# A change to a kernel

A Trainium2 kernel in raw Bass. Each change is traced through the code before it is run; then its result is given, and at the end why.

## The inputs

From the reference program:

~~~python
kernel_name = 'mk_decoder_postln_d1_seqx_r4_7a6b06'
~~~

The reference program's inputs, by name, type and shape:

~~~text
x: float32 [16, 256, 512]
ctx_2048: float32 [16, 256, 512]
L0_attn_Wq: float32 [512, 512]
L0_attn_Wk: float32 [512, 512]
L0_attn_Wv: float32 [512, 512]
L0_attn_Wo: float32 [512, 512]
L0_attn_lambda_q1: float32 [16]
L0_attn_lambda_k1: float32 [16]
L0_attn_lambda_q2: float32 [16]
L0_attn_lambda_k2: float32 [16]
L0_attn_subln_weight: float32 [32]
L0_xattn_Wq: float32 [256, 256]
L0_xattn_bq: float32 [256]
L0_xattn_Wk: float32 [256, 256]
L0_xattn_bk: float32 [256]
L0_xattn_Wv: float32 [256, 256]
L0_xattn_bv: float32 [256]
L0_xattn_Wo: float32 [256, 256]
L0_xattn_bo: float32 [256]
L0_ffn_W_up: float32 [2048, 512]
L0_ffn_W_gate: float32 [2048, 512]
L0_ffn_W_down: float32 [512, 2048]
~~~

## The kernel

This version passes the check below. Parts that the changes do not touch are left out, as marked.

~~~python
from contextlib import ExitStack
import concourse.bass as bass
from concourse import mybir
f32, f16, f8 = mybir.dt.float32, mybir.dt.float16, mybir.dt.float8e4
ALU, ACT, AX = mybir.AluOpType, mybir.ActivationFunctionType, mybir.AxisListType
P = 128
NB, T, D = 16, 256, 512
TB, KB = T // P, D // P
HEADS = 16
HD = D // HEADS // 2
NM = 2 * HEADS
CH = T
HC = CH // HEADS
E = 2048
EB = E // P
EPS = 1e-5
Q_EPS = 1e-8
LAMBDA_INIT = 0.8 - 0.6 * 2.718281828459045 ** (-0.3 * 12)
SCALE = HD ** -0.5
W_UP = 256.0
P_SHIFT = 32.0
ROWS_A = 96
ROWS_B = 98
GROUPS = 8
GCOLS = 1024
CHUNK = 1024
A_ITEMS = {1: NM // GROUPS, 2: HEADS * KB // GROUPS}
CHUNKS = {1: NM // 2, 2: HEADS * 2}
PER_GROUP = {s: CHUNKS[s] // GROUPS for s in (1, 2)}
LOOK = {1: 2, 2: 2}
NG = 4
N32, NPH = 4, 4
AV_LAG = 3
D_PARTS = 4
def product_of(s):
    return {"QK": ("QKP", *s[1:], 1), "VV": ("VVP", *s[1:], 1), "OP2": ("OP2P", 0, 1),
            "UG": ("UGP", *s[1:], 1)}.get(s[0], (s[0] + "P", *s[1:]))
def batch_order():
    o, slot_b, state = [], {}, {"last": 1, "held": None}
    def put(shift, *steps):
        for s in steps:
            if s[0] == "S" or s[0] in B_PRODUCTS and s[2:] != (1,):
                slot = 1 - (state["last"] if state["held"] is None else state["held"])
                slot_b[s[:2] if s[0] in TWO_PARTS else s] = state["last"] = slot
                if s[0] in TWO_PARTS:
                    state["held"] = slot
            if s[0] in ("UG", "LN2"):
                state["held"] = None
            o.append((shift, s))
    def up_gate(e):
        put(-1, ("UG", e), *([("UL", e - 1)] if e >= 1 else []))
    def up_gate_product(e):
        put(-1, ("UGP", e, 0), ("UGP", e, 1))
    def attention(st, extra):
        n, per = CHUNKS[st], PER_GROUP[st]
        share = A_ITEMS[st] // per
        late = {}
        lag = AV_LAG + 2
        for c in range(n + lag):
            last = c - n
            if st == 2 and last >= 0:
                break
            g = c // per + LOOK[st]
            if c < n:
                put(0, ("S", st, c))
            if st == 1 and c == 0:
                put(-1, ("CAST", 2, CHUNKS[2] - 1), ("SUB", 2, CHUNKS[2] - 1))
            put(0, *late.pop(c, []))
            if c < n and g < GROUPS:
                at = g * A_ITEMS[st] + (c % per) * share
                put(0, *[("A", st, at + i) for i in range(share)])
                if c % per == per - 1:
                    put(0, ("TM", st, g))
                    late.setdefault(c + 1, []).append(("T", st, g))
            if 1 <= c <= n:
                put(0, ("CAST", st, c - 1), ("SUB", st, c - 1))
            if st == 1 and c < AV_LAG:
                put(-1, ("AV", 2, CHUNKS[2] - AV_LAG + c))
                if c == AV_LAG - 1:
                    put(-1, ("AVE", 2, CHUNKS[2] // 4 - 1))
            for shift, step in extra.get(c, []):
                put(shift, step)
            done = c - AV_LAG
            if 0 <= done < n:
                put(0, ("AV", st, done))
                if st == 1:
                    put(0, ("AVE", 1, done))
                    if done % 4 == 3:
                        late.setdefault(c + 1, []).append(("R1", done // 4))
                        late.setdefault(c + 2, []).append(("R1N", done // 4))
                elif done % 4 == 3:
                    put(0, ("AVE", 2, done // 4))
                    if done % 16 == 15:
                        late.setdefault(c + 1, []).append(("R2", done // 16))
    first, second = {}, {}
    def at(table, c, shift, *steps):
        table.setdefault(c, []).extend((shift, s) for s in steps)
    at(first, 0, 0, ("QKD", 1))
    at(first, 3, -1, ("R2", 1))
    at(first, 3, 0, ("V2P", 0))
    at(first, 4, -1, ("OTP",), ("OT",))
    at(first, 4, 0, ("V2", 0), ("V2P", 1))
    at(first, 5, -1, ("OP2P", 0, 0))
    at(first, 6, -1, ("OP2P", 0, 1), ("LN2",))
    at(first, 6, 0, ("V2", 1))
    at(first, 7, 0, ("K2P", 0))
    at(first, 7, -1, ("LN2N",))
    at(first, 8, 0, ("LOADX",), ("K2", 0))
    at(first, 8, -1, ("FTP",))
    at(first, 9, 0, ("K2P", 1))
    at(first, 9, -1, ("FT",))
    at(first, 10, 0, ("K2", 1))
    at(first, 10, -1, ("UGP", 0, 0))
    at(first, 11, -1, ("UGP", 0, 1))
    at(first, 12, -1, ("UG", 0))
    at(first, 13, -1, ("UGP", 1, 0))
    at(first, 14, -1, ("UGP", 1, 1))
    at(first, 15, -1, ("UG", 1), ("UL", 0))
    at(first, 19, -1, ("UGP", 2, 0), ("UGP", 2, 1))
    at(first, 20, -1, ("UG", 2), ("UL", 1))
    at(second, 0, 1, ("XT",))
    for p in range(D_PARTS):
        at(second, p, -1, ("DN", 0, p))
        at(second, 17 + p, -1, ("DN", 1, p))
    at(second, 4, -1, ("FV", 0))
    at(second, 19, -1, ("FN", 0))
    at(second, 21, -1, ("FV", 1), ("FN", 1))
    at(second, 3, 1, ("XS",), ("XC",))
    at(second, 6, 1, ("CS",))
    for j in range(KB):
        at(second, 5 + 3 * j, 1, ("QKP", j, 0))
        at(second, 6 + 3 * j, 1, ("QKP", j, 1))
        at(second, 7 + 3 * j, 1, ("QK", j))
    for tb in range(TB):
        at(second, 22 + 3 * tb, 1, ("VVP", tb, 0))
        at(second, 23 + 3 * tb, 1, ("VVP", tb, 1))
        at(second, 24 + 3 * tb, 1, ("VV", tb))
    at(second, 17, 1, ("QKD", 0))
    for g in range(LOOK[1]):
        for k in range(2):
            at(second, 24 + 2 * g + k, 1, *[("A", 1, g * A_ITEMS[1] + 2 * k + i) for i in range(2)])
        at(second, 25 + 2 * g, 1, ("TM", 1, g))
        at(second, 26 + 2 * g, 1, ("T", 1, g))
    attention(1, first)
    put(0, ("ATP",), ("AT",))
    put(-1, ("UGP", 3, 0))
    put(0, ("OPP",))
    put(-1, ("UGP", 3, 1))
    put(0, ("LN1",))
    up_gate(3)
    up_gate_product(4)
    put(0, ("LN1N",), ("X1",))
    up_gate(4)
    put(-1, ("UGP", 5, 0))
    put(0, ("Q2P",))
    put(-1, ("UGP", 5, 1))
    put(0, ("Q2",))
    up_gate(5)
    up_gate_product(6)
    up_gate(6)
    up_gate_product(7)
    put(0, *[("A", 2, i) for i in range(A_ITEMS[2])])
    put(0, ("TM", 2, 0), ("T", 2, 0))
    up_gate(7)
    put(-1, ("UL", EB // 2 - 1))
    for g in range(1, LOOK[2]):
        put(0, *[("A", 2, g * A_ITEMS[2] + i) for i in range(A_ITEMS[2])])
        put(0, ("TM", 2, g), ("T", 2, g))
    attention(2, second)
    return o, slot_b
B_PRODUCTS = ("ATP", "OPP", "Q2P", "OTP", "OP2P", "FTP", "UGP")
TWO_PARTS = ("OP2P", "UGP")
ORDER, SLOT_B = batch_order()
SHIFT = {s: shift for shift, s in ORDER}
assert len(SHIFT) == len(ORDER)
OWN = [s for shift in (1, 0, -1) for sh, s in ORDER if sh == shift]
RING_B = list(SLOT_B)
RING_F = [s for _, s in ORDER if s[0] in ("QKP", "VVP", "DN") and s[2] == 0 or s[0] in ("V2P", "K2P")]
RING_A = [s for s in OWN if s[0] in ("A", "T")]
AV_RING = [s for s in OWN if s[0] == "AVE"]
SUMS = [("R1", q) for q in range(4)] + [("R2", h) for h in range(2)]
assert len(RING_A) % 2 == 0 and len(SUMS) % 2 == 0
LINKS = {"TM": 1, "R1": 6, "R2": 1, "LN1": 2, "LN2": 2, "UG": 1, "FV": 2}
def item_of(s):
    return s[:2] if s[0] in TWO_PARTS else s
def item_before(ring, slots, it, s):
    n, looped = ring.index(s), not isinstance(it, int)
    def shift_of(t):
        return SHIFT[t] if t in SHIFT else SHIFT[(*t, 0)]
    for back in range(3):
        for t in reversed(ring[:n] if back == 0 else ring):
            if slots is not None and slots[t] != slots[s]:
                continue
            if looped:
# ... lines 195 to 199 left out
def cast_on_act(st, c):
    return c < 10 if st == 1 else c % 4 != 1
def sub_on_pool(st, c):
    return c % 4 != 3 if c < (10 if st == 1 else 24) else c % 2 == 0
def sums_item(ave):
    _, st, i = ave
    return ("R1", i // 4) if st == 1 else ("R2", i // 4)
class Signal:
    def __init__(self, sem, keys, step=1, base=0):
        self.sem, self.step, self.keys, self.base = sem, step, list(keys), base
        self.place = {k: n + 1 for n, k in enumerate(self.keys)}
        assert len(self.place) == len(self.keys)
    def at(self, batch, key):
        return batch * (len(self.keys) * self.step) + (self.place[key] * self.step + self.base)
def decoder_kernel(nc, xT, x, ctx_in, wa, wx, w_ffn, sub_w, lam_in, b_qk, b_v, b_o, out):
    ctx = ExitStack()
    with ctx:
        def sb(name, shape, dt):
            return ctx.enter_context(nc.sbuf_tensor(name, shape, dt))
        def sem(name):
            return ctx.enter_context(nc.semaphore(name))
# ... lines 221 to 234 left out
        work = area_act[:, 7168:8192]
# ... lines 236 to 246 left out
        qk_h = sb("qk_h", [P, 2048], f16)
        qk_l = sb("qk_l", [P, 2048], f16)
        sums = sb("sums", [P, 2, 1056], f32)
        v1 = sb("v1", [P, TB * HEADS, 65], f16)
        v2 = sb("v2", [P, KB * HEADS, 33], f16)
# ... lines 252 to 259 left out
        bv_row = sb("bv_row", [P, CH], f32)
# ... lines 261 to 272 left out
        b_qk_sb = small[:, 8:12]
# ... lines 274 to 285 left out
        ps_a = ctx.enter_context(nc.psum_tensor("ps_a", [P, 2, 512], f32))
        ps_b = ctx.enter_context(nc.psum_tensor("ps_b", [P, 2, 1024], f32))
        ps_v = ctx.enter_context(nc.psum_tensor("ps_v", [P, 512], f32))
        ps_f = ctx.enter_context(nc.psum_tensor("ps_f", [P, 512], f32))
        slot_a = {s: n % 2 for n, s in enumerate(RING_A)}
        def bank_a(s):
            return ps_a[:, slot_a[s], :]
        def bank_b(s):
            return ps_b[:, SLOT_B[item_of(s)], :]
        def keys(*kinds):
            return [s for s in OWN if s[0] in kinds]
# ... lines 297 to 316 left out
        b_full = Signal(sem("b_full"), [("ATP",), ("OPP",), ("Q2P",), ("OTP",), ("OP2P", 0, 1)])
        proj_full = Signal(sem("proj_full"), [s for s in keys("QKP", "VVP") if s[2] == 1])
        ctx_full = Signal(sem("ctx_full"), keys("V2P", "K2P"))
# ... lines 320 to 329 left out
        ctx_hi = Signal(sem("ctx_hi"), keys("V2", "K2"))
        ctx_lo = Signal(sem("ctx_lo"), keys("V2", "K2"))
        ctx_value = Signal(sem("ctx_value"), keys("V2", "K2"))
        full_done = Signal(sem("full_done"), keys("Q2"))
# ... lines 334 to 341 left out
        attn_done = Signal(sem("attn_done"), keys("R1N", "R2"))
# ... lines 343 to 361 left out
        def cast_of(st, c):
            return (cast_act if cast_on_act(st, c) else cast_dve), ("CAST", st, c)
        def sub_of(st, c):
            return (sub_pool if sub_on_pool(st, c) else sub_dve), ("SUB", st, c)
        def b_release(item):
            taken = (item[0][:-1], *item[1:])
            return {"S": (exp_done, item), "OPP": (y_done, ("LN1",)), "OP2P": (y_done, ("LN2",)),
                    "Q2P": (full_done, taken), "FTP": (fx_lo, taken), "UGP": (hid_done, item[1:2] and item[1])}\
                .get(item[0], (lo_done, taken))
        def f_release(item):
            taken = (item[0][:-1], item[1])
            return {"DN": (fy_done, item[1]), "V2P": (ctx_value, taken), "K2P": (ctx_value, taken), "QKP": (qk_lo, taken)}\
                .get(item[0], (vv_lo, taken))
        def wait_last(eng, signal, batch, key):
            if not isinstance(batch, int) or batch > 0:
                eng.wait_ge(signal.sem, signal.at(batch - 1, key))
        def chunk_index(st, c):
            return c if st == 1 else CHUNKS[1] + c
        def chunk_before(st, c, n):
            i = chunk_index(st, c) - n
            if i < 0:
                i += len(chunks)
                return (chunks[i][1], chunks[i][2]), False
            return (chunks[i][1], chunks[i][2]), True
        def up_of(s):
            return bank_b(product_of(s)).rearrange("p (j w t) -> p j w t", j=2, w=2)[:, :, 0, :]
        def gate_of(s):
            return bank_b(product_of(s)).rearrange("p (j w t) -> p j w t", j=2, w=2)[:, :, 1, :]
        block = ctx.enter_context(nc.Block())
        def run(eng, step):
            def iteration(it):
                for shift, s in ORDER:
                    if not isinstance(it, int) or 0 <= it + shift < NB:
                        step(it + shift, s)
            iteration(-1)
            iteration(0)
            with eng.Fori(1, NB - 1) as it:
                iteration(it)
            iteration(NB - 1)
            iteration(NB)
        @block.sync
        def _(sp):
            sp.dma_start(raw[0], wa).then_inc(s_w[0], 16)
            sp.dma_start(raw[1][:, 0:2048], wx).then_inc(s_w[0], 16)
            sp.dma_start(sub_sb, sub_w).then_inc(s_const, 16)
            sp.dma_start(b_qk_sb, b_qk).then_inc(s_const, 16)
            sp.dma_start(b_o_sb, b_o).then_inc(s_const, 16)
            sp.dma_start(bv_row[:, :], b_v.partition_broadcast(P)).then_inc(s_const, 16)
            sp.dma_start(lam_sb[:, :], lam_in.partition_broadcast(P)).then_inc(s_const, 16)
            sp.dma_start(raw[2], w_ffn[2]).then_inc(s_w[3], 16)
# ... lines 412 to 415 left out
            sp.wait_ge(s_set, 5)
            def step(b, s):
                if s[0] == "XT":
                    if not isinstance(b, int) or b >= 2:
                        sp.wait_ge(hid_lo.sem, hid_lo.at(b - 2, EB // 2 - 1))
                    else:
                        wait_last(sp, x_lo, b, ("CS",))
                    sp.dma_start(stage.rearrange("p (k t) -> p k t", k=KB), xT[b, :, :, :]).then_inc(xt_in.sem, 16)
                elif s[0] == "XC":
                    sp.wait_ge(x_lo.sem, x_lo.at(b, ("XS",)))
                    sp.dma_start(stage.rearrange("p (k t) -> p k t", k=TB),
                                 ctx_in[b, :, :].rearrange("(k p) t -> p k t", p=P)).then_inc(ctx_loaded.sem, 16)
                elif s[0] == "LOADX":
                    wait_last(sp, norm_done, b, ("LN2",))
                    sp.dma_start(xr, x[b, :, :].rearrange("(k p) t -> p k t", p=P)).then_inc(x_in.sem, 16)
                elif s[0] == "QKD":
                    i = s[1]
                    if not isinstance(b, int) or b > 0:
                        wait_last(sp, scores_full, b, ("S", 2, (i + 1) * CHUNKS[2] // 2 - 1))
                    elif i == 0:
                        sp.wait_ge(s_set_pool, 7)
                    sp.wait_ge(qk_lo.sem, qk_lo.at(b, ("QK", 2 * i + 1)))
                    for which, op in ((0, q_op), (1, k_op)):
                        for r, half in enumerate((qk_h, qk_l, qk_h, qk_l) if which == 0 else (qk_h, qk_l, qk_l, qk_h)):
                            src = half[:, i * 1024:(i + 1) * 1024].rearrange("p (c w t) -> p c w t", c=2, w=2)
                            sp.dma_start(op[16 * r:16 * r + 16, i * 4096:(i + 1) * 4096], src[:, :, which, :])\
                                .then_inc(ops1_in[i].sem, 16)
                elif s[0] == "Q2":
                    for r, half in ((0, qk_h), (2, qk_h), (1, qk_l), (3, qk_l)):
                        if r == 0:
                            sp.wait_ge(hi_done.sem, hi_done.at(b, s))
                        elif r == 1:
                            sp.wait_ge(lo_done.sem, lo_done.at(b, s))
                        sp.dma_start(q_op[16 * r:16 * r + 16, :], half[:, 0:1024].rearrange("p (c t) -> p c t", c=2))\
                            .then_inc(ops2_in.sem, 16)
                elif s[0] == "AT":
                    sp.wait_ge(scores_full.sem, scores_full.at(b, ("S", 1, CHUNKS[1] - 1)))
                    sp.wait_ge(ctx_lo.sem, ctx_lo.at(b, ("K2", 1)))
                    for r, half in enumerate((qk_h, qk_l, qk_l, qk_h)):
                        sp.dma_start(k_op[16 * r:16 * r + 16, :], half[:, 1024:2048].rearrange("p (c t) -> p c t", c=2))\
                            .then_inc(ops2_in.sem, 16)
                elif s[0] == "T":
                    st, g = s[1], s[2]
                    sp.wait_ge(a_free.sem, a_free.at(b, s))
                    sp.dma_start(q_op[96:98, g * GCOLS:(g + 1) * GCOLS], mrow[:, g % NG, :])\
                        .then_inc(max_in[g % NG].sem, 16)
                elif s[0] == "FN":
                    tb = s[1]
                    sp.wait_ge(f_out.sem, f_out.at(b, tb))
                    sp.dma_start(out[b, tb * P:(tb + 1) * P, :], x2[:, tb, :]).then_inc(stored.sem, 16)
# ... lines 466 to 468 left out
        def _(pe):
# ... lines 470 to 474 left out
            def product(dst, lhs, rhs, blocks, n):
                for k in blocks:
                    (lh, ll), (rh, rl) = lhs(k), rhs(k)
                    for j, (a, c) in enumerate(((lh, rh), (lh, rl), (ll, rh))):
                        last = pe.matmul(dst, a, c, start=k == 0 and j == 0, stop=k == n - 1 and j == 2)
                return last
            def b_slot(b, s):
                before = item_before(RING_B, SLOT_B, b - SHIFT[s], item_of(s))
                if before:
                    signal, key = b_release(before[0])
                    pe.wait_ge(signal.sem, signal.at(before[1], key))
            def f_slot(b, s):
                before = item_before(RING_F, None, b - SHIFT[s], s)
                if before:
                    signal, key = f_release(before[0])
                    pe.wait_ge(signal.sem, signal.at(before[1], key))
            def a_slot(b, s):
                n = RING_A.index(s)
                if n >= 2:
                    pe.wait_ge(a_free.sem, a_free.at(b, RING_A[n - 2]))
                else:
                    wait_last(pe, a_free, b, RING_A[n - 2])
            def take_wait(dst):
                pe.matmul(dst, ident16[:, :], ident16[:, 0:1], start=True, stop=True)
            def step(b, s):
                kind = s[0]
                if (kind in B_PRODUCTS or kind == "S"):
# ... lines 502 to 504 left out
                if kind == "QKP":
                    j, w = s[1], s[2]
                    if w == 0:
                        f_slot(b, s)
                        if j == 0:
                            pe.wait_ge(x_lo.sem, x_lo.at(b, ("XS",)))
                    last = product(ps_f[:, w * T:(w + 1) * T],
                                   lambda k: (wa_h[:, w, k, j * P:(j + 1) * P], wa_l[:, w, k, j * P:(j + 1) * P]),
# ... lines 513 to 524 left out
                elif kind == "V2P":
                    f_slot(b, s)
                    if s[1] == 0:
                        pe.wait_ge(x_lo.sem, x_lo.at(b, ("CS",)))
                    for i in range(2):
                        tb = 2 * s[1] + i
                        last = product(ps_f[:, i * 256:(i + 1) * 256],
                                       lambda k: (ctx_h[:, k * D + tb * P:k * D + tb * P + P], ctx_l[:, k * D + tb * P:k * D + tb * P + P]),
                                       lambda k: (wx_h[:, 2, k, :], wx_l[:, 2, k, :]), range(TB), TB)
                    last.then_inc(ctx_full.sem, 1)
                elif kind == "K2P":
                    f_slot(b, s)
                    ob = s[1]
                    last = product(ps_f[:, :],
                                   lambda k: (wx_h[:, 1, k, ob * P:(ob + 1) * P], wx_l[:, 1, k, ob * P:(ob + 1) * P]),
                                   lambda k: (ctx_h[:, k * D:(k + 1) * D], ctx_l[:, k * D:(k + 1) * D]), range(TB), TB)
                    last.then_inc(ctx_full.sem, 1)
                elif kind in ("Q2P", "OP2P"):
                    w, src = (0, ("X1",)) if kind == "Q2P" else (3, ("OT",))
# ... lines 544 to 550 left out
                    if kind == "Q2P" or s[2] == 1:
                        last.then_inc(b_full.sem, 1)
                elif kind == "A":
                    st, i = s[1], s[2]
# ... lines 555 to 626 left out
                elif kind == "ATP":
                    pe.wait_ge(attn_done.sem, attn_done.at(b, ("R1N", 3)))
                    for cb in range(KB):
                        for tb in range(TB):
                            last = pe.transpose(dst[:, cb * T + tb * P:cb * T + tb * P + P],
                                                attn[:, tb * D + cb * P:tb * D + cb * P + P], ident[:, :])
                    last.then_inc(b_full.sem, 1)
                elif kind == "OPP":
                    pe.wait_ge(lo_done.sem, lo_done.at(b, ("AT",)))
                    pe.wait_ge(hi_done.sem, hi_done.at(b, ("AT",)))
                    for tb in range(TB):
                        last = product(dst[:, tb * 512:(tb + 1) * 512],
                                       lambda k: (act_h[:, k * T + tb * P:k * T + tb * P + P], act_l[:, k * T + tb * P:k * T + tb * P + P]),
                                       lambda k: (wa_h[:, 3, k, :], wa_l[:, 3, k, :]), range(KB), KB)
                    last.then_inc(b_full.sem, 1)
                elif kind == "OTP":
                    pe.wait_ge(attn_done.sem, attn_done.at(b, ("R2", 1)))
                    for cb in range(TB):
                        for tb in range(KB):
                            last = pe.transpose(dst[:, cb * D + tb * P:cb * D + tb * P + P],
                                                attn[:, tb * CH + cb * P:tb * CH + cb * P + P], ident[:, :])
                    last.then_inc(b_full.sem, 1)
                elif kind == "FTP":
                    pe.wait_ge(norm_done.sem, norm_done.at(b, ("LN2",)))
                    for k in range(KB):
                        for tb in range(TB):
# ... lines 653 to 655 left out
                elif kind == "UGP":
                    if s[1:] == (0, 0):
                        pe.wait_ge(fx_lo.sem, fx_lo.at(b, ("FT",)))
                        pe.wait_ge(fx_hi.sem, fx_hi.at(b, ("FT",)))
                    j = s[2]
                    if j == 0:
# ... lines 662 to 672 left out
                elif kind == "DN":
                    tb, p = s[1], s[2]
                    n = EB // D_PARTS
                    if p == 0:
                        f_slot(b, s)
                        if tb == 0:
                            pe.wait_ge(hid_hi.sem, hid_hi.at(b, EB // 2 - 1))
                            pe.wait_ge(hid_lo.sem, hid_lo.at(b, EB // 2 - 1))
                        take_wait(ps_f[:, 0:1])
                    for e in range(p * n, (p + 1) * n):
                        for half in (hid_h, hid_l):
# ... lines 684 to 690 left out
        def _(act):
# ... lines 692 to 703 left out
            def cast_chunk(eng, b, st, c):
                eng.wait_ge(exp_done.sem, exp_done.at(b, ("S", st, c)))
                before, same = chunk_before(st, c, NPH)
                if same:
                    eng.wait_ge(av_full.sem, av_full.at(b, ("AV", *before)))
                else:
                    wait_last(eng, av_full, b, ("AV", *before))
                i = chunk_index(st, c)
                return eng.activation(prob_hi[i % NPH], prob32[i % N32], ACT.Copy)
            def step(b, s):
                kind = s[0]
                if kind in ("XS", "CS"):
# ... lines 716 to 718 left out
                elif kind == "QK":
                    act.wait_ge(proj_full.sem, proj_full.at(b, product_of(s)))
                    if s[1] == 0:
                        wait_last(act, ops2_in, b, "x")
                    act.activation(qk_h[:, s[1] * 512:(s[1] + 1) * 512], ps_f[:, :], ACT.Copy, scale=1 / W_UP)\
                        .then_inc(x_hi.sem, 1)
                elif kind == "VV":
                    act.wait_ge(proj_full.sem, proj_full.at(b, product_of(s)))
                    act.activation(v1[:, s[1] * HEADS:(s[1] + 1) * HEADS, 32:64], ps_f[:, :].rearrange("p (h e) -> p h e", e=32),
                                   ACT.Copy, scale=1 / W_UP).then_inc(x_hi.sem, 1)
                elif kind in ("V2", "K2"):
                    j = s[1]
                    act.wait_ge(ctx_value.sem, ctx_value.at(b, s))
                    if s == ("K2", 0):
                        act.wait_ge(ops1_in[1].sem, ops1_in[1].at(b, "x"))
# ... lines 734 to 736 left out
                    else:
                        dst = qk_h[:, 1024 + j * 512:1536 + j * 512]
                    act.activation(dst, src, ACT.Copy).then_inc(ctx_hi.sem, 1)
                elif kind == "Q2":
                    act.wait_ge(full_done.sem, full_done.at(b, s))
                    act.activation(qk_h[:, 0:1024], work, ACT.Copy).then_inc(hi_done.sem, 1)
                elif kind in ("AT", "OT"):
                    act.wait_ge(b_full.sem, b_full.at(b, product_of(s)))
                    act.activation(act_h[:, :], bank_b(product_of(s)), ACT.Copy).then_inc(hi_done.sem, 1)
                elif kind == "X1":
                    act.wait_ge(norm_done.sem, norm_done.at(b, ("LN1",)))
# ... lines 748 to 774 left out
                elif s[0] == "FT":
                    act.wait_ge(f_full.sem, f_full.at(b, product_of(s)))
                    act.activation(fx_h[:, :], bank_b(product_of(s)), ACT.Copy).then_inc(fx_hi.sem, 1)
                elif s[0] == "UG":
                    e = s[1]
                    act.wait_ge(f_full.sem, f_full.at(b, product_of(s)))
                    if e >= 1:
                        act.wait_ge(hid_done.sem, hid_done.at(b, e - 1))
# ... lines 783 to 790 left out
        def _(pool):
# ... lines 792 to 801 left out
            pool.wait_ge(s_const, 80)
            pool.tensor_scalar(sub_s, sub_sb, W_UP * (1.0 - LAMBDA_INIT), None, ALU.mult).then_inc(s_set_pool, 1)
            pool.wait_ge(s_set, 5)
            pool.memset(q_op[64:96, :], 0.0).then_inc(s_set_pool, 1)
            pool.memset(k_op[64:96, :], 0.0).then_inc(s_set_pool, 1)
            pool.memset(k_op[96:98, :], -1.0).then_inc(s_set_pool, 1)
            def step(b, s):
                if s[0] == "SUB" and sub_on_pool(*s[1:]):
                    st, c = s[1], s[2]
                    signal, key = cast_of(st, c)
                    pool.wait_ge(signal.sem, signal.at(b, key))
                    i = chunk_index(st, c)
                    pool.tensor_tensor(prob_lo[i % NPH], prob32[i % N32], prob_hi[i % NPH], ALU.subtract)\
                        .then_inc(sub_pool.sem, 1)
                elif s[0] == "R1":
                    pool.wait_ge(ms_done.sem, ms_done.at(b, s))
                    pool.tensor_tensor(rrms[:, s[1] % 2, :], msq[:, :], neg_half, ALU.pow).then_inc(rms_done.sem, 1)
                elif s[0] in ("LN1", "LN2"):
                    pool.wait_ge(var_done.sem, var_done.at(b, s))
                    pool.tensor_tensor(rstd[:, 0, :], var[:, 0, :], neg_half[:, 0:2], ALU.pow).then_inc(rstd_done.sem, 1)
                elif s[0] == "FV":
                    tb = s[1]
                    pool.wait_ge(fvar_done.sem, fvar_done.at(b, tb))
                    pool.tensor_tensor(rstd[:, 1, tb:tb + 1], var[:, 1, tb:tb + 1], neg_half[:, 0:1], ALU.pow)\
                        .then_inc(frstd_done.sem, 1)
            run(pool, step)
        @block.vector
        def _(dve):
            steps = [0]
            def setup_step(ins):
                steps[0] += 1
                ins.then_inc(s_set, 1)
                dve.wait_ge(s_set, steps[0])
            dve.wait_ge(s_set_act, 1)
# ... lines 836 to 847 left out
            chain = [0]
            def chained(ins):
                chain[0] += 1
                ins.then_inc(s_chain, 1)
                dve.wait_ge(s_chain, chain[0])
            chained(dve.tensor_tensor(lam[:, 0, :, :], lam[:, 0, :, :], lam[:, 1, :, :], ALU.mult))
# ... lines 854 to 872 left out
            setup_step(dve.memset(msq[:, :], 1.0))
            def linked(b, s, k, ins, signal=None):
                signal = signal or link
                ins.then_inc(signal.sem, 1)
                dve.wait_ge(signal.sem, signal.at(b, (s, k)))
            def layer_norm(b, s, k0, src, part, blocks, signal, ready):
                for tb in blocks:
                    last = dve.bn_stats(stats[:, part, tb, :], src[:, tb, :])
                linked(b, s, k0, last, signal)
                dve.memset(wait_col[:, part:part + 1], 0.0)
                for tb in blocks:
                    last = dve.bn_aggr(mv[:, part, tb, :], stats[:, part, tb, :])
                linked(b, s, k0 + 1, last, signal)
                dve.tensor_scalar(var[:, part, blocks[0]:blocks[-1] + 1], mv[:, part, blocks[0]:blocks[-1] + 1, 1],
                                  EPS, None, ALU.add).then_inc(ready.sem, 1)
            def block_norm(b, s):
                item = ("OPP",) if s[0] == "LN1" else ("OP2P", 0, 1)
                dve.wait_ge(b_full.sem, b_full.at(b, item))
                for tb in range(TB):
                    last = dve.scalar_tensor_tensor(out=xr[:, tb, :], in0=bank_b(item)[:, tb * 512:(tb + 1) * 512],
                                                    scalar=1 / W_UP, in1=xr[:, tb, :], op0=ALU.mult, op1=ALU.add)
                last.then_inc(y_done.sem, 1)
                dve.wait_ge(y_done.sem, y_done.at(b, s))
                layer_norm(b, s, 0, xr, 0, (0, 1), norm_link, var_done)
            def block_scale(b, s):
                dve.wait_ge(rstd_done.sem, rstd_done.at(b, (s[0][:-1],)))
                if s[0] == "LN2N":
                    wait_last(dve, stored, b, 1)
                dst = xr if s[0] == "LN1N" else x2
                for tb in range(TB):
                    last = dve.tensor_scalar(dst[:, tb, :], xr[:, tb, :], mv[:, 0, tb, 0:1], rstd[:, 0, tb:tb + 1],
                                             ALU.subtract, ALU.mult)
                last.then_inc(norm_done.sem, 1)
            def attn_heads(q):
                return attn.rearrange("p (t h e) -> p t h e", t=TB, h=HEADS)[:, :, 4 * q:4 * q + 4, :]
            def step(b, s):
                kind = s[0]
                if kind in ("XS", "CS", "QK", "VV"):
                    dve.wait_ge(x_hi.sem, x_hi.at(b, s))
                    if kind == "XS":
                        ins = dve.tensor_tensor(fx_l[:, :], stage, fx_h[:, :], ALU.subtract)
                    elif kind == "CS":
                        ins = dve.tensor_tensor(ctx_l[:, :], stage, ctx_h[:, :], ALU.subtract)
                    elif kind == "QK":
                        cols = slice(s[1] * 512, (s[1] + 1) * 512)
                        ins = dve.scalar_tensor_tensor(out=qk_l[:, cols], in0=ps_f[:, :], scalar=1 / W_UP,
                                                       in1=qk_h[:, cols], op0=ALU.mult, op1=ALU.subtract)
                    else:
                        rows = slice(s[1] * HEADS, (s[1] + 1) * HEADS)
                        ins = dve.scalar_tensor_tensor(out=v1[:, rows, 0:32], in0=ps_f[:, :].rearrange("p (h e) -> p h e", e=32),
                                                       scalar=1 / W_UP, in1=v1[:, rows, 32:64], op0=ALU.mult, op1=ALU.subtract)
                    ins.then_inc({"QK": qk_lo, "VV": vv_lo}.get(kind, x_lo).sem, 1)
                elif kind in ("V2", "K2"):
                    j = s[1]
                    value = work[:, j * 512:(j + 1) * 512]
                    if kind == "V2":
                        wait_last(dve, attn_done, b, ("R2", 1))
                    else:
                        dve.wait_ge(ctx_lo.sem, ctx_lo.at(b, ("V2", j)))
                    dve.wait_ge(ctx_full.sem, ctx_full.at(b, product_of(s)))
                    if kind == "V2":
                        ins = dve.scalar_tensor_tensor(
                            out=value.rearrange("p (k n) -> p k n", k=2), in0=ps_f[:, :].rearrange("p (k n) -> p k n", k=2),
                            scalar=1 / W_UP, in1=bv_row[:, :].unsqueeze(1).to_broadcast([P, 2, CH]),
                            op0=ALU.mult, op1=ALU.add)
                    else:
                        ins = dve.tensor_scalar(value, ps_f[:, :], 1 / W_UP, b_qk_sb[:, TB + j:TB + j + 1], ALU.mult, ALU.add)
                    ins.then_inc(ctx_value.sem, 1)
                    dve.wait_ge(ctx_hi.sem, ctx_hi.at(b, s))
                    if kind == "V2":
                        rows = slice(j * 32, (j + 1) * 32)
                        ins = dve.tensor_tensor(v2[:, rows, 0:16], value.rearrange("p (h e) -> p h e", e=16),
                                                v2[:, rows, 16:32], ALU.subtract)
                    else:
                        cols = slice(1024 + j * 512, 1536 + j * 512)
                        ins = dve.tensor_tensor(qk_l[:, cols], value, qk_h[:, cols], ALU.subtract)
                    ins.then_inc(ctx_lo.sem, 1)
                elif kind in ("AT", "OT", "X1", "Q2"):
                    if kind == "Q2":
                        dve.wait_ge(b_full.sem, b_full.at(b, product_of(s)))
                        for ob in range(TB):
                            last = dve.tensor_scalar(work[:, ob * 512:(ob + 1) * 512],
                                                     bank_b(product_of(s))[:, ob * 512:(ob + 1) * 512],
                                                     1 / W_UP, b_qk_sb[:, ob:ob + 1], ALU.mult, ALU.add)
                        last.then_inc(full_done.sem, 1)
                    dve.wait_ge(hi_done.sem, hi_done.at(b, s))
                    if kind == "Q2":
                        ins = dve.tensor_tensor(qk_l[:, 0:1024], work, qk_h[:, 0:1024], ALU.subtract)
                    elif kind in ("AT", "OT"):
                        ins = dve.tensor_tensor(act_l[:, :], bank_b(product_of(s)), act_h[:, :], ALU.subtract)
                    else:
                        ins = dve.tensor_tensor(act_l[:, :], xr.rearrange("p b n -> p (b n)"), act_h[:, :], ALU.subtract)
                    ins.then_inc(lo_done.sem, 1)
                    if kind == "X1":
                        dve.wait_ge(lo_done.sem, lo_done.at(b, s))
                        for tb in range(TB):
                            dve.tensor_scalar(xr[:, tb, :], xr[:, tb, :], b_o_sb[:, tb:tb + 1], None, ALU.add)
                elif kind == "A":
                    st, i = s[1], s[2]
                    g, n = divmod(i, A_ITEMS[st])
                    dve.wait_ge(a_full.sem, a_full.at(b, s))
                    if st == 1:
                        dve.tensor_reduce(mcol[:, g % NG, 2 * n:2 * n + 2], bank_a(s).rearrange("p (t k) -> p t k", t=TB),
                                          AX.X, ALU.max).then_inc(a_free.sem, 1)
                    else:
                        dve.tensor_reduce(mcol[:, g % NG, n:n + 1], bank_a(s), AX.X, ALU.max).then_inc(a_free.sem, 1)
                elif kind == "TM":
                    st, g = s[1], s[2]
                    dve.wait_ge(a_free.sem, a_free.at(b, ("A", st, (g + 1) * A_ITEMS[st] - 1)))
                    linked(b, s, 0, dve.tensor_scalar(mhl[:, g % NG, 0:8], mcol[:, g % NG, :], -P_SHIFT, None, ALU.add), split_link)
                    dve.scalar_tensor_tensor(out=mhl[:, g % NG, 8:16], in0=mcol[:, g % NG, :], scalar=-P_SHIFT,
                                             in1=mhl[:, g % NG, 0:8], op0=ALU.add, op1=ALU.subtract)\
# ... lines 985 to 1006 left out
                elif kind == "R1":
                    q = s[1]
                    if q <= 1:
                        dve.wait_ge(ctx_lo.sem, ctx_lo.at(b, ("K2" if q else "V2", 1)))
                    dve.wait_ge(av_free.sem, av_free.at(b, ("AVE", 1, 4 * q + 3)))
                    src = sums[:, SUMS.index(s) % 2, 0:1040].rearrange("p (r e) -> p r e", e=65)
# ... lines 1013 to 1016 left out
                    linked(b, s, 1, dve.tensor_scalar(odd, odd, nlam, None, ALU.mult))
                    dve.tensor_tensor(avr, src[:, :, 0:32], src[:, :, 32:64], ALU.add).then_inc(sums_read.sem, 1)
                    dve.wait_ge(sums_read.sem, sums_read.at(b, s))
                    linked(b, s, 2, dve.tensor_tensor(avr, avr, r.unsqueeze(2).to_broadcast([P, 16, 32]), ALU.mult))
# ... lines 1021 to 1025 left out
                    linked(b, s, 5, dve.tensor_reduce(msq[:, :].rearrange("p (t h) -> p t h", t=TB), sq, AX.X, ALU.add))
                    dve.tensor_scalar(msq[:, :], msq[:, :], 1.0 / 32, EPS, ALU.mult, ALU.add).then_inc(ms_done.sem, 1)
                elif kind == "R1N":
                    q = s[1]
                    dve.wait_ge(rms_done.sem, rms_done.at(b, ("R1", q)))
                    dst = attn_heads(q)
                    dve.tensor_tensor(dst, dst, rrms[:, q % 2, :].rearrange("p (t h) -> p t h", t=TB).unsqueeze(3)
                                      .to_broadcast([P, TB, 4, 32]), ALU.mult).then_inc(attn_done.sem, 1)
                elif kind == "R2":
                    half = s[1]
                    if half == 0:
                        dve.wait_ge(lo_done.sem, lo_done.at(b, ("Q2",)))
                    else:
                        dve.wait_ge(attn_done.sem, attn_done.at(b, ("R2", 0)))
                    dve.wait_ge(av_free.sem, av_free.at(b, ("AVE", 2, 4 * half + 3)))
                    src = sums[:, SUMS.index(s) % 2, :].rearrange("p (r e) -> p r e", e=33)
                    r = rec[:, :]
                    linked(b, s, 0, dve.reciprocal(r, src[:, :, 32]))
                    dve.tensor_tensor(av.rearrange("p (r e) -> p r e", e=16), src[:, :, 0:16], src[:, :, 16:32], ALU.add)\
                        .then_inc(sums_read.sem, 1)
                    dve.wait_ge(sums_read.sem, sums_read.at(b, s))
                    dst = attn.rearrange("p (t h e) -> p t h e", t=KB, h=HEADS)[:, :, 8 * half:8 * half + 8, :]
                    dve.tensor_tensor(dst, av.rearrange("p (h t e) -> p t h e", h=8, t=KB),
                                      r.rearrange("p (h t) -> p t h", h=8).unsqueeze(3).to_broadcast([P, KB, 8, 16]),
                                      ALU.mult).then_inc(attn_done.sem, 1)
                elif kind in ("LN1", "LN2"):
                    if kind == "LN1":
                        dve.wait_ge(x_in.sem, x_in.at(b, "x"))
                    block_norm(b, s)
                elif kind in ("LN1N", "LN2N"):
                    block_scale(b, s)
                elif kind == "FT":
                    dve.wait_ge(fx_hi.sem, fx_hi.at(b, s))
                    dve.tensor_tensor(fx_l[:, :], bank_b(product_of(s)), fx_h[:, :], ALU.subtract).then_inc(fx_lo.sem, 1)
                elif kind == "UG":
                    e = s[1]
                    dve.wait_ge(tanh_done.sem, tanh_done.at(b, e))
                    if e >= 2:
                        dve.wait_ge(hid_lo.sem, hid_lo.at(b, e - 2))
                    elif not isinstance(b, int) or b < NB - 1:
                        dve.wait_ge(x_lo.sem, x_lo.at(b + 1, ("CS",)))
                    linked(b, s, 0, dve.scalar_tensor_tensor(out=hid32[:, e % 2, :, :], in0=tanh_b[:, :, :], scalar=1.0,
                                                             in1=up_of(s), op0=ALU.add, op1=ALU.mult), flink)
                    dve.scalar_tensor_tensor(out=hid32[:, e % 2, :, :], in0=gate_of(s), scalar=1.0 / 16,
                                             in1=hid32[:, e % 2, :, :], op0=ALU.mult, op1=ALU.mult)\
                        .then_inc(hid_done.sem, 1)
                elif kind == "UL":
                    e = s[1]
                    dve.wait_ge(hid_hi.sem, hid_hi.at(b, e))
                    dve.tensor_tensor(hid_l[:, e * 512:(e + 1) * 512], hid32[:, e % 2, :, :].rearrange("p j t -> p (j t)"),
                                      hid_h[:, e * 512:(e + 1) * 512], ALU.subtract).then_inc(hid_lo.sem, 1)
                elif kind == "FV":
                    tb = s[1]
                    dve.wait_ge(down_full.sem, down_full.at(b, tb))
                    dve.scalar_tensor_tensor(out=x2[:, tb, :], in0=ps_f[:, :], scalar=down_sc, in1=x2[:, tb, :],
                                             op0=ALU.mult, op1=ALU.add).then_inc(fy_done.sem, 1)
                    dve.wait_ge(fy_done.sem, fy_done.at(b, tb))
                    layer_norm(b, s, 0, x2, 1, (tb,), flink, fvar_done)
                elif kind == "FN":
                    tb = s[1]
                    dve.wait_ge(frstd_done.sem, frstd_done.at(b, tb))
                    dve.tensor_scalar(x2[:, tb, :], x2[:, tb, :], mv[:, 1, tb, 0:1], rstd[:, 1, tb:tb + 1],
                                      ALU.subtract, ALU.mult).then_inc(f_out.sem, 1)
            run(dve, step)
def kernel(**inputs):
# ... lines 1091 to 1094 left out
    def rows_first(w):
        wt = w.T
        n = wt.shape[0] // P
        return np.ascontiguousarray(wt.reshape(n, P, wt.shape[1]).transpose(1, 0, 2)).reshape(P, -1)
    def channel_order(matrices):
        order = np.empty((matrices // 8, HD, 8), np.int64)
        for cb in range(matrices // 8):
            for j in range(8):
                m = (cb // 2) * 16 + j * 2 + cb % 2
                order[cb, :, j] = m * HD + np.arange(HD)
        return order.reshape(-1)
    c1, c2 = channel_order(NM), channel_order(HEADS)
    L, X = "L0_attn_", "L0_xattn_"
    arrays = {
# ... lines 1109 to 1117 left out
        "sub_w": np.tile(a[L + "subln_weight"], P // 32).reshape(P, 1),
# ... lines 1119 to 1124 left out
    args = [nc.dram_tensor(f"in_{k}", v.shape, f32, kind="ExternalInput").ap() for k, v in arrays.items()]
    args.append(nc.dram_tensor("out_0", (NB, T, D), f32, kind="ExternalOutput").ap())
# ... lines 1127 to 1130 left out
~~~

## The check

Each version is built for the chip and then run in the instruction-level simulator with its race detector on. The run must end, and the outputs must be finite and agree with the reference within bounds. A version can fail by a data race, a semaphore race, a deadlock, NaN or inf, wrong values, a read of memory that it has not written, or a refusal by the build. The simulator fills memory that was never written with NaN and refuses most reads of bytes that still belong to an earlier tile.

## Change 1, to the kernel above

~~~diff
--- before.py
+++ after.py
@@ -42,9 +42,9 @@
             if s[0] == "S" or s[0] in B_PRODUCTS and s[2:] != (1,):
                 slot = 1 - (state["last"] if state["held"] is None else state["held"])
                 slot_b[s[:2] if s[0] in TWO_PARTS else s] = state["last"] = slot
-                if s[0] in TWO_PARTS:
+                if s[0] in ("OTP", "FTP", *TWO_PARTS):
                     state["held"] = slot
-            if s[0] in ("UG", "LN2"):
+            if s[0] in ("OTL", "FTL", "UG", "LN2"):
                 state["held"] = None
             o.append((shift, s))
     def up_gate(e):
@@ -92,32 +92,39 @@
                     put(0, ("AVE", 2, done // 4))
                     if done % 16 == 15:
                         late.setdefault(c + 1, []).append(("R2", done // 16))
+            for shift, step in extra.get(c + 0.5, []):
+                put(shift, step)
     first, second = {}, {}
     def at(table, c, shift, *steps):
         table.setdefault(c, []).extend((shift, s) for s in steps)
     at(first, 0, 0, ("QKD", 1))
+    at(first, 2.5, 0, ("V2P", 0))
     at(first, 3, -1, ("R2", 1))
-    at(first, 3, 0, ("V2P", 0))
-    at(first, 4, -1, ("OTP",), ("OT",))
-    at(first, 4, 0, ("V2", 0), ("V2P", 1))
-    at(first, 5, -1, ("OP2P", 0, 0))
-    at(first, 6, -1, ("OP2P", 0, 1), ("LN2",))
-    at(first, 6, 0, ("V2", 1))
-    at(first, 7, 0, ("K2P", 0))
-    at(first, 7, -1, ("LN2N",))
-    at(first, 8, 0, ("LOADX",), ("K2", 0))
-    at(first, 8, -1, ("FTP",))
-    at(first, 9, 0, ("K2P", 1))
-    at(first, 9, -1, ("FT",))
-    at(first, 10, 0, ("K2", 1))
-    at(first, 10, -1, ("UGP", 0, 0))
-    at(first, 11, -1, ("UGP", 0, 1))
-    at(first, 12, -1, ("UG", 0))
-    at(first, 13, -1, ("UGP", 1, 0))
-    at(first, 14, -1, ("UGP", 1, 1))
-    at(first, 15, -1, ("UG", 1), ("UL", 0))
-    at(first, 19, -1, ("UGP", 2, 0), ("UGP", 2, 1))
-    at(first, 20, -1, ("UG", 2), ("UL", 1))
+    at(first, 4.5, -1, ("OTP",))
+    at(first, 5, -1, ("OT",))
+    at(first, 6, -1, ("OTL",))
+    for j in range(2):
+        at(first, 3 + 2 * j, 0, ("V2", j))
+        at(first, 4 + 2 * j, 0, ("V2L", j))
+        at(first, 7 + 2 * j, 0, ("K2", j))
+        at(first, 8 + 2 * j, 0, ("K2L", j))
+    at(first, 4, 0, ("V2P", 1))
+    at(first, 6, 0, ("K2P", 0))
+    at(first, 7, -1, ("OP2P", 0, 0))
+    at(first, 8, 0, ("K2P", 1))
+    at(first, 8, -1, ("OP2P", 0, 1))
+    at(first, 9, -1, ("LN2",))
+    at(first, 10, -1, ("LN2N",))
+    at(first, 10, 0, ("LOADX",))
+    at(first, 11, -1, ("FTP",))
+    at(first, 12, -1, ("FT",))
+    at(first, 13, -1, ("FTL",))
+    at(first, 14, -1, ("UGP", 0, 0))
+    at(first, 15, -1, ("UGP", 0, 1))
+    at(first, 16, -1, ("UG", 0), ("UGP", 1, 0))
+    at(first, 17, -1, ("UGP", 1, 1))
+    at(first, 19, -1, ("UG", 1), ("UL", 0), ("UGP", 2, 0))
+    at(first, 20, -1, ("UGP", 2, 1))
     at(second, 0, 1, ("XT",))
     for p in range(D_PARTS):
         at(second, p, -1, ("DN", 0, p))
@@ -125,16 +132,20 @@
     at(second, 4, -1, ("FV", 0))
     at(second, 19, -1, ("FN", 0))
     at(second, 21, -1, ("FV", 1), ("FN", 1))
-    at(second, 3, 1, ("XS",), ("XC",))
-    at(second, 6, 1, ("CS",))
+    at(second, 3.5, 1, ("XS",))
+    at(second, 4, 1, ("XSL",), ("XC",))
+    at(second, 8.5, 1, ("CS",))
+    at(second, 9, 1, ("CSL",))
     for j in range(KB):
         at(second, 5 + 3 * j, 1, ("QKP", j, 0))
         at(second, 6 + 3 * j, 1, ("QKP", j, 1))
-        at(second, 7 + 3 * j, 1, ("QK", j))
+        at(second, 6.5 + 3 * j, 1, ("QK", j))
+        at(second, 7 + 3 * j, 1, ("QKL", j))
     for tb in range(TB):
         at(second, 22 + 3 * tb, 1, ("VVP", tb, 0))
         at(second, 23 + 3 * tb, 1, ("VVP", tb, 1))
-        at(second, 24 + 3 * tb, 1, ("VV", tb))
+        at(second, 23.5 + 3 * tb, 1, ("VV", tb))
+        at(second, 24 + 3 * tb, 1, ("VVL", tb))
     at(second, 17, 1, ("QKD", 0))
     for g in range(LOOK[1]):
         for k in range(2):
@@ -142,19 +153,20 @@
         at(second, 25 + 2 * g, 1, ("TM", 1, g))
         at(second, 26 + 2 * g, 1, ("T", 1, g))
     attention(1, first)
-    put(0, ("ATP",), ("AT",))
+    put(-1, ("UG", 2), ("UL", 1))
+    put(0, ("ATP",), ("AT",), ("ATL",))
     put(-1, ("UGP", 3, 0))
     put(0, ("OPP",))
     put(-1, ("UGP", 3, 1))
     put(0, ("LN1",))
     up_gate(3)
     up_gate_product(4)
-    put(0, ("LN1N",), ("X1",))
+    put(0, ("LN1N",), ("X1",), ("X1L",))
     up_gate(4)
     put(-1, ("UGP", 5, 0))
     put(0, ("Q2P",))
     put(-1, ("UGP", 5, 1))
-    put(0, ("Q2",))
+    put(0, ("Q2",), ("Q2L",))
     up_gate(5)
     up_gate_product(6)
     up_gate(6)
@@ -170,6 +182,7 @@
     return o, slot_b
 B_PRODUCTS = ("ATP", "OPP", "Q2P", "OTP", "OP2P", "FTP", "UGP")
 TWO_PARTS = ("OP2P", "UGP")
+LOW = ("XSL", "CSL", "QKL", "VVL", "V2L", "K2L", "ATL", "OTL", "X1L", "Q2L", "FTL")
 ORDER, SLOT_B = batch_order()
 SHIFT = {s: shift for shift, s in ORDER}
 assert len(SHIFT) == len(ORDER)
@@ -907,7 +920,10 @@
                 return attn.rearrange("p (t h e) -> p t h e", t=TB, h=HEADS)[:, :, 4 * q:4 * q + 4, :]
             def step(b, s):
                 kind = s[0]
-                if kind in ("XS", "CS", "QK", "VV"):
+                low = kind in LOW
+                if low:
+                    kind, s = kind[:-1], (kind[:-1], *s[1:])
+                if kind in ("XS", "CS", "QK", "VV") and low:
                     dve.wait_ge(x_hi.sem, x_hi.at(b, s))
                     if kind == "XS":
                         ins = dve.tensor_tensor(fx_l[:, :], stage, fx_h[:, :], ALU.subtract)
@@ -925,36 +941,38 @@
                 elif kind in ("V2", "K2"):
                     j = s[1]
                     value = work[:, j * 512:(j + 1) * 512]
-                    if kind == "V2":
-                        wait_last(dve, attn_done, b, ("R2", 1))
+                    if not low:
+                        if kind == "V2":
+                            wait_last(dve, attn_done, b, ("R2", 1))
+                        else:
+                            dve.wait_ge(ctx_lo.sem, ctx_lo.at(b, ("V2", j)))
+                        dve.wait_ge(ctx_full.sem, ctx_full.at(b, product_of(s)))
+                        if kind == "V2":
+                            ins = dve.scalar_tensor_tensor(
+                                out=value.rearrange("p (k n) -> p k n", k=2), in0=ps_f[:, :].rearrange("p (k n) -> p k n", k=2),
+                                scalar=1 / W_UP, in1=bv_row[:, :].unsqueeze(1).to_broadcast([P, 2, CH]),
+                                op0=ALU.mult, op1=ALU.add)
+                        else:
+                            ins = dve.tensor_scalar(value, ps_f[:, :], 1 / W_UP, b_qk_sb[:, TB + j:TB + j + 1], ALU.mult, ALU.add)
+                        ins.then_inc(ctx_value.sem, 1)
                     else:
-                        dve.wait_ge(ctx_lo.sem, ctx_lo.at(b, ("V2", j)))
-                    dve.wait_ge(ctx_full.sem, ctx_full.at(b, product_of(s)))
-                    if kind == "V2":
-                        ins = dve.scalar_tensor_tensor(
-                            out=value.rearrange("p (k n) -> p k n", k=2), in0=ps_f[:, :].rearrange("p (k n) -> p k n", k=2),
-                            scalar=1 / W_UP, in1=bv_row[:, :].unsqueeze(1).to_broadcast([P, 2, CH]),
-                            op0=ALU.mult, op1=ALU.add)
-                    else:
-                        ins = dve.tensor_scalar(value, ps_f[:, :], 1 / W_UP, b_qk_sb[:, TB + j:TB + j + 1], ALU.mult, ALU.add)
-                    ins.then_inc(ctx_value.sem, 1)
-                    dve.wait_ge(ctx_hi.sem, ctx_hi.at(b, s))
-                    if kind == "V2":
-                        rows = slice(j * 32, (j + 1) * 32)
-                        ins = dve.tensor_tensor(v2[:, rows, 0:16], value.rearrange("p (h e) -> p h e", e=16),
-                                                v2[:, rows, 16:32], ALU.subtract)
-                    else:
-                        cols = slice(1024 + j * 512, 1536 + j * 512)
-                        ins = dve.tensor_tensor(qk_l[:, cols], value, qk_h[:, cols], ALU.subtract)
-                    ins.then_inc(ctx_lo.sem, 1)
-                elif kind in ("AT", "OT", "X1", "Q2"):
-                    if kind == "Q2":
-                        dve.wait_ge(b_full.sem, b_full.at(b, product_of(s)))
-                        for ob in range(TB):
-                            last = dve.tensor_scalar(work[:, ob * 512:(ob + 1) * 512],
-                                                     bank_b(product_of(s))[:, ob * 512:(ob + 1) * 512],
-                                                     1 / W_UP, b_qk_sb[:, ob:ob + 1], ALU.mult, ALU.add)
-                        last.then_inc(full_done.sem, 1)
+                        dve.wait_ge(ctx_hi.sem, ctx_hi.at(b, s))
+                        if kind == "V2":
+                            rows = slice(j * 32, (j + 1) * 32)
+                            ins = dve.tensor_tensor(v2[:, rows, 0:16], value.rearrange("p (h e) -> p h e", e=16),
+                                                    v2[:, rows, 16:32], ALU.subtract)
+                        else:
+                            cols = slice(1024 + j * 512, 1536 + j * 512)
+                            ins = dve.tensor_tensor(qk_l[:, cols], value, qk_h[:, cols], ALU.subtract)
+                        ins.then_inc(ctx_lo.sem, 1)
+                elif kind == "Q2" and not low:
+                    dve.wait_ge(b_full.sem, b_full.at(b, product_of(s)))
+                    for ob in range(TB):
+                        last = dve.tensor_scalar(work[:, ob * 512:(ob + 1) * 512],
+                                                 bank_b(product_of(s))[:, ob * 512:(ob + 1) * 512],
+                                                 1 / W_UP, b_qk_sb[:, ob:ob + 1], ALU.mult, ALU.add)
+                    last.then_inc(full_done.sem, 1)
+                elif kind in ("AT", "OT", "X1", "Q2") and low:
                     dve.wait_ge(hi_done.sem, hi_done.at(b, s))
                     if kind == "Q2":
                         ins = dve.tensor_tensor(qk_l[:, 0:1024], work, qk_h[:, 0:1024], ALU.subtract)
@@ -1054,7 +1072,7 @@
                     block_norm(b, s)
                 elif kind in ("LN1N", "LN2N"):
                     block_scale(b, s)
-                elif kind == "FT":
+                elif kind == "FT" and low:
                     dve.wait_ge(fx_hi.sem, fx_hi.at(b, s))
                     dve.tensor_tensor(fx_l[:, :], bank_b(product_of(s)), fx_h[:, :], ALU.subtract).then_inc(fx_lo.sem, 1)
                 elif kind == "UG":
~~~

### Trace

1. Hunks.
   - `batch_order`/`put`: OTP and FTP now hold their `ps_b` slot until OTL and FTL.
   - `attention`: gains a half-position hook, `extra.get(c + 0.5, [])`, at the end of trip c.
   - `first`: splits V2/K2/OT/FT from their L steps and moves OTP, OP2P, LN2, FTP, UGP, UG and LOADX.
   - `second`: splits XS/CS/QK/VV into a base step and an L step, with the base at half positions.
   - Tail: `UG 2`/`UL 1` come after attention 1, and ATL, X1L, Q2L are added.
   - `LOW` tuple is added.
   - DVE `step`: an L step renames itself to its base, and the base/low bodies separate. No new buffer, semaphore or shape.

2. Do the L names reach any handler wrongly? SP compares `s[0]` exactly, the pool too, and the printed PE and ACT branches use exact kinds. On DVE, `kind, s = kind[:-1], (kind[:-1], *s[1:])` turns `("K2L",1)` into `("K2",1)`, so `product_of(s)` and every `.at(b, s)` use existing keys. A base XS, AT or FT on DVE falls past its `and low` branch and does nothing. Base V2/K2/Q2 produce `ctx_value` or `full_done` only. Each semaphore still gets one increment per key.

3. Do signal values still match increment order? `keys` reads OWN, which follows ORDER. For shift 1, ACT order becomes XS (3.5), QK 0 (6.5), CS (8.5), QK 1 (9.5); formerly CS preceded QK 0. A Signal built by `keys("XS","CS","QK","VV")` follows this. The construction of `x_hi` is left out, so only the visible pattern speaks for it. `x_lo` gets XS (XSL at 4) then CS (CSL at 9). `ctx_value`, `ctx_hi`, `ctx_lo` all run V2 0, V2 1, K2 0, K2 1. `b_full` lists ATP, OPP, Q2P, OTP, OP2P, and PE issues them so per batch.

4. `ps_b` slots, traced with h for OTP's slot. OTP at 4.5 takes h; S5 and S6 both take 1-h, S6 waiting `exp_done` of S5. ACT OT at 5 and DVE OTL at 6 read h. OTL clears `held`; last is 1-h, so S7 takes h and its predecessor is OTP, released by `(lo_done, taken)` with taken `("OT",)`. OTL precedes S7 in ORDER.
   OP2P at 7 takes 1-h; S8 and S9 take h; LN2 at 9 clears; S10 takes 1-h and waits `y_done` of LN2. S11 takes h, FTP 1-h, S12 and S13 h; FTL at 13 clears; S14 takes 1-h behind `fx_lo` of FT.
   UGP 0 at 14 takes h behind S13; S15 takes 1-h. UG 0 at 16 clears before UGP 1 in the same list; UGP 1 takes h again, behind `hid_done` of 0. UG 1 at 19 clears; UGP 2 takes 1-h behind S15. UG 2 clears before ATP, which takes h behind `hid_done` of 1. No two holds overlap. The body of `item_before` is partly left out, but it searches by the slot table, which is recomputed.

5. Tail: UGP 3 takes 1-h behind UGP 2, OPP takes h behind ATP (`lo_done` of AT, raised by ATL just before). UGP 4 takes 1-h behind UGP 3. UL indices: 0 at 19, 1 after attention, then `up_gate(3)` issues UL 2, and so on to 7. Each occurs once, as `assert len(SHIFT) == len(ORDER)` requires.

6. `ps_f`, first: V2P 0 at 2.5 waits `vv_lo` of VV 1 (VVL 1 at second 27, the iteration before) and `x_lo` of CS (position 9). V2 0 at 3 drains it; V2P 1 at 4 waits `ctx_value` of V2 0; V2 1 at 5; K2P 0 at 6; K2 0 at 7; K2P 1 at 8; K2 1 at 9. Every drain precedes the next product.
   Second: FV 0 at 4 frees it for QKP 0 at 5; QKL 0 at 7, QKP 1 at 8; QKL 3 at 16, DN 1 at 17; FV 1 at 21, VVP 0 at 22; VVL 0 at 24, VVP 1 at 25. No cycle. The largest half position, 26.5, is served because the stage-2 loop runs c to 31.

7. `work`: V2 0 at 3 follows R2 1 in the same list and waits `wait_last(dve, attn_done, b, ("R2", 1))`. V2L 0 at 4 waits `ctx_hi`, so ACT has read the value. Can a DVE step in between overwrite it? R1 0 falls at c=7 (late), after V2L 1 at 6, and waits `ctx_lo` of V2 1. K2 0 now follows R1 0 in c=7 without R1N 0 between them. If R1's scratch lies in `work`, its reads must have ended: links 0 to 5 each wait, and the reduce of `sq` is itself `linked(b, s, 5, ...)`. Lines 1021-1025 are left out, though link keys 3 and 4 belong there. R1N 0 at 8 touches `attn`, `rrms` only. K2L 0 at 8, K2 1 at 9, K2L 1 at 10; R1 1 comes at 11 and waits K2 1. Order kept, by issue and by completion semaphores; the Trainium skill's Vector page warns that same-engine read-after-write needs the semaphore, and `dve.wait_ge(ctx_hi...)` supplies one that follows `ctx_value`.

8. `attn`: OTP at 4.5 reads the cross-attention result. R1 0 at c=7 rewrites it. OTL at 6 waited `hi_done` of OT, which ACT raised after `b_full` of OTP, so the PE reads have ended.

9. Does OP2P meet finished `act_h`/`act_l`? It is at 7; OT at 5, OTL at 6; its own waits are in left-out lines naming `src = ("OT",)`. FTP at 11 waits `norm_done` of LN2, raised by LN2N at 10. UGP 0 at 14 waits `fx_lo`, raised at 13. LOADX at 10 waits the same `norm_done` after LN2N, so `xr` is not overwritten while read.

10. Input staging: XT at 0, XS at 3.5, XSL at 4, XC after it in the same list waiting `x_lo` of XS; CS at 8.5, CSL at 9. QKP 0 at 5 waits XS. UG 0 of the next iteration waits `x_lo` of CS for `b + 1`. Two DMAs into `stage` are thus separated by completion waits, as the skill's DMA page demands.

11. `qk_h`: K2 0 waits `ops1_in[1]` of QKD 1 (position 0). QK 0 on ACT waits `ops2_in`. QKL and K2L follow through `x_hi`/`ctx_hi`. QKD 0 at 17 needs QK 1's low, at 10.

12. Does any engine block at a base step on a later L step in a cycle? SP's Q2 waits `lo_done` of Q2, raised at Q2L, the very next entry; DVE needs nothing from SP there. Other visible waits on low results come after the L step. Peeled iterations skip by shift, and each L step has its base's shift: OTL and FTL -1, V2L/K2L/ATL/X1L/Q2L 0, XSL/CSL/QKL/VVL 1.

13. Weighing: slots, `ps_f`, `work`, `attn` and `stage` all close on the waits traced, some of them in left-out lines. The riskiest new access is K2 0's write of `work` directly behind R1 0, closed by link 5's wait; the residual doubt is the left-out build of `x_hi` under the CS/QK swap. The forecast is a pass.

Verdict before the run: it passes the check (chance of passing: 85 in 100).

### Result

The version passed the check.

## Why change 1 passed

A near version deadlocked:

~~~text
DeadlockException: Deadlock detected!
simulate(): machine quiescent with 7 timeline(s) still parked — deadlock:
  Core 0: DVE waits for PE, PE waits for DVE.
  The program has branches, so an instruction said to be still to come may never run.
  Core 0: DVE is stuck at I-9534 (TensorCopy, kernel.py:1007): a_full (Sem122) is 136 and must be >= 137. PE I-2093 (Matmult, kernel.py:576) adds 1 on each pass of its loop, and PE is stuck in that loop at I-2423; 213 more instructions would add to it.
[cut]
~~~

From that version to this one:

~~~diff
--- before.py
+++ after.py
@@ -43,7 +43,7 @@
                 slot = 1 - (state["last"] if state["held"] is None else state["held"])
                 slot_b[s[:2] if s[0] in TWO_PARTS else s] = state["last"] = slot
-                if s[0] in TWO_PARTS:
+                if s[0] in ("OTP", "FTP", *TWO_PARTS):
                     state["held"] = slot
-            if s[0] in ("UG", "LN2"):
+            if s[0] in ("OTL", "FTL", "UG", "LN2"):
                 state["held"] = None
             o.append((shift, s))
~~~

The point most likely to break is a `ps_b` slot whose low half is now read one step later. With OTP, FTP among the kinds that set `held`, S5 and S6 both take the slot opposite OTP. OTL, at trip 6, clears `held`, so the first score chunk into OTP's slot is S7. PE's wait there, `lo_done` of OT, is raised one trip earlier.

Without the hold, S6 takes OTP's slot. PE then waits at S6 for `lo_done` of OT, which DVE raises at OTL, last in its work among the trip-6 entries concerned. Before OTL, DVE must take T(1,4), whose PE half comes after S6. Each waits for the other, as the message says.

The number fits. If `a_full` counts A and T, there are 112 per batch; T(1,4) has place 25, and batch 1 gives 112 + 25 = 137, the printed value. The stuck instruction is a TensorCopy, so it is likely DVE's T step; the signal's definition and that handler are left out. Iteration 1 is the first in which OT exists.

The original kernel put OTP and OT, with its low half, together at trip 4, before S6, and needed no hold. For FTP, the printed lines show without a hold at least a PE stall at S13; a deadlock there is not run. The rule comes from the code: a slot's releasing step must precede, on its engine, anything that needs PE past the next taker.

On a chip. No chip run of this version is shown, and a pass in the simulator leaves that open.

The trace in hindsight. The forecast was right. Step 4 decided it: it walked the slots with the hold and noted "OTL precedes S7 in ORDER", S7 being the next taker of OTP's slot; in the near version the next taker is S6, which OTL follows. It did not say what S6 would do without the hold, namely wait on OTL behind T(1,4). Step 13 named `work` as the riskiest access, while the near run shows the slot hold was the risk. Steps 3, 4, 7 and 9 leaned on left-out lines: the build of `x_hi`, the body of `item_before`, R1's link keys 3 and 4, and OP2P's own waits. The pass settles those doubts for the simulator only.

To carry over. When a step that releases a double-buffered slot is split off and moved later in a fixed schedule, walk the slot alternation and confirm that no taker of that slot is issued before the releasing step, counting what the releasing engine must first receive from the waiting one.
